# A change to a kernel

A Trainium2 kernel in raw Bass. Each change is traced through the code before it is run; then its result is given, and at the end why.

## The inputs

The reference program's inputs, by name, type and shape:

~~~text
x: float32 [2, 512, 128]
ctx_1024: float32 [2, 77, 128]
fside_BxSxS2_0: float32 [2, 512, 77]
mask_BxSxS2_ik1: int32 [2, 512, 77]
g_xattn: float32 [1]
g_ffn: float32 [1]
L0_xattn_wq_k: float32 [128, 128]
L0_xattn_wq_b: float32 [128]
L0_xattn_wk_k: float32 [128, 128]
L0_xattn_wk_b: float32 [128]
L0_xattn_wv_k: float32 [128, 128]
L0_xattn_wv_b: float32 [128]
L0_xattn_wo_k: float32 [128, 128]
L0_xattn_wo_b: float32 [128]
L0_ffn_ln_gamma: float32 [128]
L0_ffn_ln_beta: float32 [128]
L0_ffn_router_w: float32 [128, 8]
L0_ffn_gate_up_w: float32 [8, 128, 1024]
L0_ffn_down_w: float32 [8, 512, 128]
L0_ffn_shared_gate_up_w: float32 [128, 256]
L0_ffn_shared_down_w: float32 [128, 128]
~~~

## The kernel

This version passes the check below. Parts that the changes do not touch are left out, as marked.

~~~python
from contextlib import ExitStack
import concourse.bass as bass
from concourse import mybir
ALU = mybir.AluOpType
ACT = mybir.ActivationFunctionType
F32 = mybir.dt.float32
F32R = mybir.dt.float32r
BF16 = mybir.dt.bfloat16
I32 = mybir.dt.int32
U32 = mybir.dt.uint32
AX_X = mybir.AxisListType.X
def gated_block(nc, x, ctx_in, group_prob, mask, g_xattn, g_ffn, wq, bq, wk, bk, wv, bv, wo, bo,
                ln_gamma, ln_beta, router_w, gate_up_w, down_w, sh_gate_up_w, sh_down_w, out):
    P = 128
    B, S, D = x.shape
    S2 = ctx_in.shape[1]
    KP = S2 + S2 % 2
    H, DH = 16, D // 16
    G = 4
    HG = H // G
    TPB = S // P
    NT = B * TPB
    TOK = B * S
    E, F = down_w.shape[0], down_w.shape[1]
    FS = sh_down_w.shape[0]
    FC = F // P
    TOPK = 2
    PAIRS = TOPK * NT
    SLOT_TILES = TOK * TOPK // P + E - 1
    JC = SLOT_TILES + SLOT_TILES % 2
    EPS = 1e-5
    SP = 3 * P // G
    QSCALE = float(DH) ** -0.5
    assert D == P and FS == P and H == G * HG and HG * KP <= 512
    x_tiles = x.rearrange("b (t p) d -> p (b t) d", p=P)
    gp_tiles = group_prob.rearrange("b (t p) k -> p (b t) k", p=P)
    mask_tiles = mask.rearrange("b (t p) k -> p (b t) k", p=P)
    out_tiles = out.rearrange("b (t p) d -> p (b t) d", p=P)
    normed_dram = nc.dram_tensor("normed_rows", (TOK, D), F32, kind="Internal").ap()
    chosen_dram = nc.dram_tensor("chosen_rows", (TOPK * TOK + SLOT_TILES * P, D), F32, kind="Internal").ap()
    with ExitStack() as ctx:
        def sb(name, shape, dt=F32):
            return ctx.enter_context(nc.sbuf_tensor(name, shape, dt))
        attention = ExitStack()
        def at(name, shape, dt=F32):
            return attention.enter_context(nc.sbuf_tensor(name, shape, dt))
        def sem(name):
            return ctx.enter_context(nc.semaphore(name))
        quad = ctx.enter_context(nc.psum_tensor("banks0to3", [P, 4, 512], F32))
        bank = [quad[:, i, :] for i in range(4)] + \
            [ctx.enter_context(nc.psum_tensor(f"bank{i}", [P, 512], F32))[:] for i in range(4, 8)]
        x_sb = sb("x_sb", [P, NT, D])
        wo_sb = sb("wo_sb", [P, D])
        col_sb = sb("col_sb", [P, 2])
        gates_sb = sb("gates_sb", [P, 2])
# ... lines 56 to 60 left out
        ident = sb("ident", [P, P])
        ident_r = sb("ident_r", [P, P], F32R)
# ... lines 63 to 65 left out
        iota_i = sb("iota_i", [P, P], I32)
# ... lines 67 to 71 left out
        neghalf = sb("neghalf", [P, NT])
        z_sb = sb("z_sb", [P, NT, D])
        zT = sb("zT", [P, TOK])
        tanh_g = sb("tanh_g", [P, 2])
        xb = sb("xb", [P, NT, D])
        x1 = sb("x1", [P, NT, D])
        ctx_sb = at("ctx_sb", [S2, B, D])
        gp_sb = at("gp_sb", [P, NT, S2])
        mask_sb = at("mask_sb", [P, NT, S2], I32)
        wq_sb, wk_sb, wv_sb = (at(n, [P, D]) for n in ("wq_sb", "wk_sb", "wv_sb"))
        wq3 = at("wq3", [P, G, 3, P // G])
        wk3 = at("wk3", [P, G, 3, P // G])
        bq_sb = at("bq_sb", [SP, G])
        bk_sb = at("bk_sb", [SP, G])
        bv_sb = at("bv_sb", [S2, D])
        bo_sb = at("bo_sb", [P, D])
        part_i = at("part_i", [SP, HG], I32)
        part_b = at("part_b", [SP, HG], I32)
        headsel = at("headsel", [SP, HG])
        stats = at("stats", [P, NT, 6])
        meanvar = at("meanvar", [P, NT, 2])
        veps = at("veps", [P, NT])
        rstd = at("rstd", [P, NT])
        q_stack = at("q_stack", [SP, G, TOK], F32R)
        ctxT = at("ctxT", [P, B, S2])
        k_full = at("k_full", [SP, G, B, S2])
        k_hi = at("k_hi", [SP, G, B, S2], F32R)
        k_stack = at("k_stack", [SP, G, B, HG, KP], F32R)
        v_pad = at("v_pad", [S2, B, G, HG, HG, DH])
        neg = at("neg", [P, NT, S2])
        neg_hi = at("neg_hi", [P, NT, KP], F32R)
        neg_lo = at("neg_lo", [P, NT, KP], F32R)
        bo_g = at("bo_g", [P, D])
# ... lines 105 to 177 left out
        chosen = sb("chosen", [P, TOPK, NT, D])
        sum1 = xb
        result = x_sb
        names = """x_in0 x_in1 ctx_in kv_in q_in col_in bias_in gp_in mask_in small_in sh_in gate_in
            w_in const iota_s headsel_s ident_s identr_s
            stats_s mv_s veps_s rstd_s z_s zT_ps zT_sb q_ps qhi_s qlo_s
            ctxT_ps ctxT_sb wq3_s wk3_s k_ps kf_s khi_s klo_s ks_s kz_s v_ps vz_s v_s neg_s negz_s neghi_s neglo_s tanh_s bog_s xb_s hotr_s
            score_s max_s shift_s exp_s prob_s pt_ps pt_sb o_ps r_ps r_sb sum_s rsum_s rwide_s
            att_s y_ps x1_s st2_s mv2_s ve2_s rs2_s ve3_s rs3_s rr_s z2_s z2_out x2_ps x2_s
            log_ps dstep gap_s egap_s member_s rank_ps cnt_ps vals_s list_ps list_s expert_s
# ... lines 188 to 193 left out
        def _(sp):
            sp.dma_start(x_sb[:, 0:TPB, :], x_tiles[:, 0:TPB, :]).then_inc(s["x_in0"], 16)
            sp.dma_start(wq_sb[:], wq).then_inc(s["q_in"], 16)
            sp.dma_start(x_sb[:, TPB:NT, :], x_tiles[:, TPB:NT, :]).then_inc(s["x_in1"], 16)
            sp.dma_start(gp_sb[:], gp_tiles).then_inc(s["gp_in"], 16)
            sp.dma_start(wo_sb[:], wo).then_inc(s["small_in"], 16)
            sp.dma_start(router_sb[:], router_w).then_inc(s["small_in"], 16)
            sp.dma_start(shgu_sb[:], sh_gate_up_w).then_inc(s["sh_in"], 16)
            sp.dma_start(shdown_sb[:], sh_down_w).then_inc(s["sh_in"], 16)
            for e in range(E):
                sp.dma_start(gu_sb[:, e * 2 * F:(e + 1) * 2 * F], gate_up_w[e]).then_inc(s["w_in"], 16)
                sp.dma_start(down_sb[:, e * FC * D:(e + 1) * FC * D].rearrange("p (c d) -> p c d", c=FC),
                             down_w[e].rearrange("(c p) d -> p c d", p=P)).then_inc(s["w_in"], 16)
            sp.wait_ge(s["z2_s"], NT)
            sp.dma_start(normed_dram.rearrange("(t p) d -> p t d", p=P), z2[:]).then_inc(s["z2_out"], 16)
            sp.wait_ge(s["scat_s"], 16 * SLOT_TILES)
            sp.dma_start(chosen[:], chosen_dram[0:TOPK * TOK, :].rearrange("(k t p) d -> p k t d", k=TOPK, p=P))\
                .then_inc(s["chosen_s"], 16)
            sp.wait_ge(s["result_s"], 1)
            sp.dma_start(out_tiles, result[:]).then_inc(s["out_s"], 16)
            sp.wait_ge(s["out_s"], 16)
        @block.gpsimd
        def _(pool):
            pool.memset(neghalf[:], -0.5).then_inc(s["const"], 1)
            pool.memset(ident[:], 0.0).then_inc(s["const"], 1)
            pool.wait_ge(s["const"], 2)
            pool.affine_select(out=ident[:], in_=ident[:], compare_op=ALU.not_equal, fill=1.0, base=0,
                               pattern=[[-1, P]], channel_multiplier=1).then_inc(s["ident_s"], 1)
            pool.iota(part_i[:], [[0, HG]], base=0, channel_multiplier=1).then_inc(s["iota_s"], 1)
            pool.iota(iota_i[:], [[1, P]], base=0, channel_multiplier=0).then_inc(s["iota_s"], 1)
            pool.wait_ge(s["veps_s"], 1)
            pool.tensor_tensor(rstd[:], veps[:], neghalf[:], ALU.pow).then_inc(s["rstd_s"], 1)
            pool.memset(v_pad[:], 0.0).then_inc(s["vz_s"], 1)
            pool.memset(k_stack[:, :, :, :, S2:KP].bitcast(F32), 0.0).then_inc(s["kz_s"], 1)
            pool.iota(row_i[:], [[TOK, TOPK], [P, NT]], base=0, channel_multiplier=1).then_inc(s["iota_s"], 1)
            pool.iota(dump_i[:], [[P, JC]], base=TOPK * TOK, channel_multiplier=1).then_inc(s["iota_s"], 1)
            pool.memset(ones[:], 1.0).then_inc(s["const"], 1)
            pool.memset(earlier[:], 1.0).then_inc(s["const"], 1)
# ... lines 232 to 234 left out
                               pattern=[[1, P]], channel_multiplier=-1).then_inc(s["const"], 1)
            pool.affine_select(out=upto[:], in_=upto[:], compare_op=ALU.is_ge, fill=0.0, base=0,
                               pattern=[[1, E], [-1, E]], channel_multiplier=0).then_inc(s["const"], 1)
            pool.wait_ge(s["bog_s"], 1)
            pool.wait_ge(s["x_in0"], 16)
            pool.wait_ge(s["x_in1"], 16)
            pool.tensor_tensor(xb[:], x_sb[:], bo_g[:].rearrange("p (a d) -> p a d", a=1).to_broadcast([P, NT, D]),
                               ALU.add).then_inc(s["xb_s"], 1)
            pool.wait_ge(s["gp_in"], 16)
            for t in range(NT):
                u = t % 2
# ... lines 246 to 262 left out
            def scatter(j):
                pool.wait_ge(s["yy_s"], j + 1)
                pool.indirect_dma_start(chosen_dram, bass.IndirectOffsetOnAxis(ap=sidx[:, j:j + 1], axis=0),
                                        y_all[:, j, :], None).then_inc(s["scat_s"], 16)
# ... lines 267 to 272 left out
        @block.scalar
        def _(act):
            act.dma_start(ctx_sb[:], ctx_in.rearrange("b k d -> k b d")).then_inc(s["ctx_in"], 16)
            act.dma_start(wk_sb[:], wk).then_inc(s["kv_in"], 16)
            act.dma_start(wv_sb[:], wv).then_inc(s["kv_in"], 16)
            act.dma_start(bv_sb[:], bv.rearrange("(a d) -> a d", a=1).to_broadcast([S2, D])).then_inc(s["kv_in"], 16)
            for dst, v in ((bk_sb, bk), (bq_sb, bq)):
                for a in range(3):
                    with nc.allow_non_contiguous_dma(reason="a bias on the partitions of its rows"):
                        act.dma_start(dst[32 * a:32 * a + 32, :], v.rearrange("(g r) -> r g", g=G))\
                            .then_inc(s["bias_in"], 16)
            act.dma_start(mask_sb[:], mask_tiles).then_inc(s["mask_in"], 16)
            act.dma_start(gates_sb[:, 0:1], g_xattn.rearrange("(a d) -> a d", a=1).to_broadcast([P, 1])).then_inc(s["gate_in"], 16)
            act.dma_start(gates_sb[:, 1:2], g_ffn.rearrange("(a d) -> a d", a=1).to_broadcast([P, 1])).then_inc(s["gate_in"], 16)
            for n, v in enumerate((ln_gamma, ln_beta)):
                act.dma_start(col_sb[:, n:n + 1], v.rearrange("(d a) -> d a", a=1)).then_inc(s["col_in"], 16)
            act.dma_start(bo_sb[:], bo.rearrange("(a d) -> a d", a=1).to_broadcast([P, D])).then_inc(s["gate_in"], 16)
            def evac(dst, src):
                return act.activation(dst, src, ACT.Copy)
            def thrice(dst, src):
                return act.activation(dst[:], src[:].rearrange("p (g a r) -> p g a r", g=G, a=1)
                                      .to_broadcast([P, G, 3, P // G]), ACT.Copy)
            act.wait_ge(s["kv_in"], 48)
            thrice(wk3, wk_sb).then_inc(s["wk3_s"], 1)
            act.wait_ge(s["ctxT_ps"], 1)
            evac(ctxT[:], bank[2][:, 0:B * S2].rearrange("p (b k) -> p b k", b=B)).then_inc(s["ctxT_sb"], 1)
            act.wait_ge(s["q_in"], 16)
            thrice(wq3, wq_sb).then_inc(s["wq3_s"], 1)
            for b in range(B):
                act.wait_ge(s["zT_ps"], b + 1)
                evac(zT[:, b * S:(b + 1) * S], bank[4 + b]).then_inc(s["zT_sb"], 1)
                if b == 0:
                    act.wait_ge(s["bias_in"], 96)
                for g in range(G):
                    act.wait_ge(s["q_ps"], b * G + g + 1)
                    act.activation(q_stack[:, g, b * S:(b + 1) * S], bank[g][0:SP, :], ACT.Identity,
                                   bias=bq_sb[:, g:g + 1]).then_inc(s["qhi_s"], 1)
            act.wait_ge(s["gate_in"], 48)
            act.activation(tanh_g[:], gates_sb[:], ACT.Tanh).then_inc(s["tanh_s"], 1)
            def exp_tile(t):
                u = t % 2
                act.wait_ge(s["shift_s"], t + 1)
                if t >= 2:
                    act.wait_ge(s["prob_s"], t - 1)
                    act.wait_ge(s["sum_s"], t - 1)
                act.activation(expd[:, u], shifted[:, u], ACT.Exp).then_inc(s["exp_s"], 1)
            def back_tile(t):
                u = t % 2
                for i in range(HG):
                    act.wait_ge(s["pt_ps"], HG * t + i + 1)
                    if i == 0 and t >= 2:
                        act.wait_ge(s["o_ps"], t - 1)
                    evac(probT[0:S2, u, i], bank[4 + i % 2][0:S2, :].rearrange("p (g q) -> p g q", g=G))\
                        .then_inc(s["pt_sb"], 1)
                act.wait_ge(s["r_ps"], t + 1)
                if t >= 2:
                    act.wait_ge(s["att_s"], t - 1)
                evac(rsumT[:, u], bank[6 + u][:, P:2 * P]).then_inc(s["r_sb"], 1)
            for t in range(NT + 2):
                if t >= 2:
                    back_tile(t - 2)
                if t < NT:
                    exp_tile(t)
            for b in range(B):
                act.wait_ge(s["x2_ps"], b + 1)
                act.activation(x2T[:, b * S:(b + 1) * S], bank[b], ACT.Identity, bias=col_sb[:, 1:2],
                               scale=col_sb[:, 0:1]).then_inc(s["x2_s"], 1)
            act.wait_ge(s["gap_s"], 1)
            act.activation(egap[:], gap[:], ACT.Exp).then_inc(s["egap_s"], 1)
# ... lines 342 to 345 left out
            def silu_tile(j, u):
                act.wait_ge(s["clip_s"], j + 1)
                act.activation(silu[:, u], gate[:, u], ACT.Silu).then_inc(s["silu_s"], 1)
            def hidT_tile(j, u):
                act.wait_ge(s["hT_ps"], j + 1)
                evac(hidT[:, u], bank[6]).then_inc(s["hT_s"], 1)
            def y_tile(j, u):
                act.wait_ge(s["yy_ps"], j + 1)
                act.activation(y_all[:, bass.ds(j, 1), :].rearrange("p a d -> p (a d)"), bank[7][:, 0:D],
                               ACT.Copy, scale=wslot[:, bass.ds(j, 1)]).then_inc(s["yy_s"], 1)
# ... lines 356 to 372 left out
        def _(pe):
            pe.wait_ge(s["ident_s"], 1)
            pe.wait_ge(s["ctx_in"], 16)
            for b in range(B):
                m = pe.transpose(bank[2][:, b * S2:(b + 1) * S2], ctx_sb[:, b, :], ident[0:S2, 0:S2])
            m.then_inc(s["ctxT_ps"], 1)
            pe.wait_ge(s["ctxT_sb"], 1)
            pe.wait_ge(s["kv_in"], 48)
            pe.wait_ge(s["wk3_s"], 1)
            for g in range(G):
                m = pe.matmul(bank[4 + g // 2][0:SP, (g % 2) * B * S2:(g % 2 + 1) * B * S2],
                              wk3[:, g].rearrange("p a r -> p (a r)"),
                              ctxT[:].rearrange("p b k -> p (b k)"), start=True, stop=True)
            m.then_inc(s["k_ps"], 1)
            for b in range(B):
                m = pe.matmul(bank[6 + b][0:S2, 0:D], ctxT[:, b, :], wv_sb[:], start=True, stop=True)
            m.then_inc(s["v_ps"], 1)
            pe.wait_ge(s["kf_s"], 1)
            for b in range(B):
                pe.wait_ge(s["z_s"], TPB * (b + 1))
                for t in range(TPB):
                    m = pe.transpose(bank[4 + b][:, t * P:(t + 1) * P], z_sb[:, b * TPB + t, :], ident[:])
                m.then_inc(s["zT_ps"], 1)
            pe.wait_ge(s["wq3_s"], 1)
            for b in range(B):
                pe.wait_ge(s["zT_sb"], b + 1)
                for g in range(G):
                    if b > 0:
                        pe.wait_ge(s["qlo_s"], (b - 1) * G + g + 1)
                        pe.wait_ge(s["qhi_s"], (b - 1) * G + g + 1)
                    pe.matmul(bank[g][0:SP, :],
                              wq3[:, g].rearrange("p a r -> p (a r)"),
                              zT[:, b * S:(b + 1) * S], start=True, stop=True).then_inc(s["q_ps"], 1)
            def scores(t):
                b = t // TPB
                if t == 0:
                    pe.wait_ge(s["identr_s"], 1)
                    pe.wait_ge(s["neglo_s"], 1)
                    pe.wait_ge(s["neghi_s"], 1)
                    pe.wait_ge(s["negz_s"], 2)
                    pe.wait_ge(s["ks_s"], G)
                    pe.wait_ge(s["kz_s"], 1)
                    pe.wait_ge(s["qlo_s"], B * G)
                    pe.wait_ge(s["qhi_s"], B * G)
                else:
                    pe.wait_ge(s["shift_s"], t)
                for g in range(G):
                    dst = bank[g][:, 0:HG * KP]
                    for n, part in enumerate((neg_hi, neg_lo)):
                        pe.matmul(dst, ident_r[:], part[:, t:t + 1, :].to_broadcast([P, HG, KP]),
                                  start=(n == 0), stop=False)
                    m = pe.matmul(dst, q_stack[:, g, t * P:(t + 1) * P],
                                  k_stack[:, g, b].rearrange("p i k -> p (i k)"), start=False, stop=True)
                m.then_inc(s["score_s"], 1)
            def attend(t):
                b, u = t // TPB, t % 2
                pe.wait_ge(s["prob_s"], t + 1)
                if t == 0:
                    pe.wait_ge(s["zT_sb"], B)
                    pe.wait_ge(s["v_s"], B * HG)
                def turn(i):
                    k = HG * t + i
                    if k >= 2:
                        pe.wait_ge(s["pt_sb"], k - 1)
                    for g in range(G):
                        m = pe.transpose(bank[4 + i % 2][0:S2, g * P:(g + 1) * P], prob[:, u, G * g + i, :], ident[:])
                    m.then_inc(s["pt_ps"], 1)
                def weigh(i):
                    pe.wait_ge(s["pt_sb"], HG * t + i + 1)
                    if i == 0 and t >= 2:
                        pe.wait_ge(s["x1_s"], t - 1)
                    for g in range(G):
                        m = pe.matmul(bank[6 + u][32 * g:32 * g + 32, 0:P],
                                      v_pad[:, b, g, i].rearrange("p a d -> p (a d)"), probT[0:S2, u, i, g, :],
                                      start=(i == 0), stop=(i == HG - 1))
                    return m
                turn(0)
                turn(1)
                for i in range(HG):
                    m = weigh(i)
                    if i + 2 < HG:
                        turn(i + 2)
                m.then_inc(s["o_ps"], 1)
                pe.wait_ge(s["rwide_s"], t + 1)
                pe.transpose(bank[6 + u][:, P:2 * P], rsum_wide[:, u].rearrange("p h d -> p (h d)"), ident[:])\
                    .then_inc(s["r_ps"], 1)
            def project(t):
                pe.wait_ge(s["att_s"], t + 1)
                if t == 0:
                    pe.wait_ge(s["small_in"], 32)
                pe.matmul(bank[6 + t % 2][:, 2 * P:2 * P + D], attT[:, t % 2], wo_sb[:], start=True, stop=True).then_inc(s["y_ps"], 1)
            for t in range(NT + 3):
                if t < NT:
                    scores(t)
                if 2 <= t < NT + 2:
                    attend(t - 2)
                if t >= 3:
                    project(t - 3)
            for b in range(B):
                pe.wait_ge(s["z2_s"], TPB * (b + 1))
                for t in range(TPB):
                    m = pe.transpose(bank[b][:, t * P:(t + 1) * P], z2[:, b * TPB + t, :], ident[:])
# ... lines 475 to 570 left out
        def _(dve):
            steps = [0]
            def step(ins):
                steps[0] += 1
                ins.then_inc(s["dstep"], 1)
                dve.wait_ge(s["dstep"], steps[0])
            def layer_stats(b, src, st, mv, name_st):
                for t in range(b * TPB, (b + 1) * TPB):
                    dve.bn_stats(st[:, t, :], src[:, t, :]).then_inc(s[name_st], 1)
                for t in range(b * TPB, (b + 1) * TPB):
                    dve.wait_ge(s[name_st], t + 1)
                    dve.bn_aggr(mv[:, t, :], st[:, t, :]).then_inc(s["mv_s"], 1)
            for b in range(B):
                dve.wait_ge(s[f"x_in{b}"], 16)
                layer_stats(b, x_sb, stats, meanvar, "stats_s")
            dve.wait_ge(s["mv_s"], NT)
            dve.tensor_scalar(veps[:], meanvar[:, :, 1], EPS, None, ALU.add).then_inc(s["veps_s"], 1)
            dve.memset(neg_hi[:, :, S2:KP].bitcast(F32), 0.0).then_inc(s["negz_s"], 1)
            dve.memset(neg_lo[:, :, S2:KP].bitcast(F32), 0.0).then_inc(s["negz_s"], 1)
            dve.wait_ge(s["mask_in"], 16)
            step(dve.tensor_scalar(neg[:], mask_sb[:], -1.0, 1e9, ALU.add, ALU.mult))
            dve.tensor_copy(neg_hi[:, :, 0:S2], neg[:]).then_inc(s["neghi_s"], 1)
            dve.wait_ge(s["neghi_s"], 1)
            dve.tensor_tensor(neg_lo[:, :, 0:S2], neg[:], neg_hi[:, :, 0:S2].bitcast(F32), ALU.subtract)\
                .then_inc(s["neglo_s"], 1)
            dve.wait_ge(s["ident_s"], 1)
            dve.tensor_copy(ident_r[:], ident[:]).then_inc(s["identr_s"], 1)
            dve.wait_ge(s["rstd_s"], 1)
            for t in range(NT):
                dve.tensor_scalar(z_sb[:, t, :], x_sb[:, t, :], meanvar[:, t, 0:1], rstd[:, t:t + 1],
                                  ALU.subtract, ALU.mult).then_inc(s["z_s"], 1)
            dve.wait_ge(s["iota_s"], 2)
            step(dve.tensor_scalar(part_b[:], part_i[:], 3, HG - 1, ALU.logical_shift_right, ALU.bitwise_and))
            step(dve.tensor_tensor(headsel[:], part_b[:], iota_i[0:SP, 0:HG], ALU.is_equal))
            dve.wait_ge(s["k_ps"], 1)
            dve.wait_ge(s["bias_in"], 96)
            for g in range(G):
                m = dve.tensor_scalar(k_full[:, g], bank[4 + g // 2][0:SP, (g % 2) * B * S2:(g % 2 + 1) * B * S2]
                                      .rearrange("p (b k) -> p b k", b=B), bk_sb[:, g:g + 1], QSCALE,
                                      ALU.add, ALU.mult)
            m.then_inc(s["kf_s"], 1)
            dve.wait_ge(s["kf_s"], 1)
            low = slice(2 * P // G, SP)
            dve.tensor_copy(k_hi[low], k_full[low]).then_inc(s["khi_s"], 1)
            dve.wait_ge(s["khi_s"], 1)
            dve.tensor_tensor(k_full[low], k_full[low], k_hi[low].bitcast(F32), ALU.subtract).then_inc(s["klo_s"], 1)
            dve.wait_ge(s["klo_s"], 1)
            for g in range(G):
                for b in range(B):
                    m = dve.tensor_tensor(k_stack[:, g, b, :, 0:S2],
                                          k_full[:, g, b:b + 1, :].to_broadcast([SP, HG, S2]),
                                          headsel[:].rearrange("p (i a) -> p i a", a=1).to_broadcast([SP, HG, S2]),
                                          ALU.mult)
                m.then_inc(s["ks_s"], 1)
            dve.wait_ge(s["v_ps"], 1)
            dve.wait_ge(s["kv_in"], 48)
            dve.wait_ge(s["vz_s"], 1)
            for b in range(B):
                for i in range(HG):
                    dve.tensor_tensor(
                        v_pad[:, b, :, i, i, :],
                        bank[6 + b][0:S2, 0:D].rearrange("p (g i d) -> p g i d", g=G, i=HG)[:, :, i, :],
                        bv_sb[:].rearrange("p (g i d) -> p g i d", g=G, i=HG)[:, :, i, :], ALU.add)\
                        .then_inc(s["v_s"], 1)
            mid = slice(P // G, 2 * P // G)
            for b in range(B):
                for g in range(G):
                    dve.wait_ge(s["qhi_s"], b * G + g + 1)
                    q_mid = q_stack[mid, g, b * S:(b + 1) * S]
                    dve.scalar_tensor_tensor(out=q_mid, in0=bank[g][mid, :], scalar=bq_sb[mid, g:g + 1],
                                             in1=q_mid.bitcast(F32), op0=ALU.add, op1=ALU.subtract)\
                        .then_inc(s["qlo_s"], 1)
            dve.wait_ge(s["tanh_s"], 1)
            dve.wait_ge(s["gate_in"], 48)
            dve.tensor_scalar(bo_g[:], bo_sb[:], tanh_g[:, 0:1], None, ALU.mult).then_inc(s["bog_s"], 1)
            def soft_sum(t):
                u = t % 2
                dve.wait_ge(s["exp_s"], t + 1)
                dve.tensor_reduce(sums[:, u, :], expd[:, u], AX_X, ALU.add).then_inc(s["sum_s"], 1)
                dve.wait_ge(s["sum_s"], t + 1)
                dve.reciprocal(rsum[:, u, :], sums[:, u, :]).then_inc(s["rsum_s"], 1)
                dve.wait_ge(s["rsum_s"], t + 1)
                if t >= 2:
                    dve.wait_ge(s["r_ps"], t - 1)
                dve.tensor_copy(rsum_wide[:, u], rsum[:, u, :].rearrange("p (h a) -> p h a", a=1)
                                .to_broadcast([P, H, DH])).then_inc(s["rwide_s"], 1)
# ... lines 657 to 668 left out
            def stats_2(t):
                dve.wait_ge(s["x1_s"], t + 1)
                dve.bn_stats(stats2[:, t, :], x1[:, t, :]).then_inc(s["st2_s"], 1)
            score_view = quad[:, :, 0:HG * KP].rearrange("p g (i k) -> p g i k", i=HG)[:, :, :, 0:S2]
            def by_group(ap):
                return ap.rearrange("p (g i) k -> p g i k", g=G)
            for t in range(NT + 4):
# ... lines 676 to 681 left out
                if t < NT:
# ... lines 683 to 689 left out
                    dve.tensor_tensor(by_group(shifted[:, u]), score_view,
                                      by_group(top[:, u, :].rearrange("p (h a) -> p h a", a=1).to_broadcast([P, H, S2])),
                                      ALU.subtract).then_inc(s["shift_s"], 1)
                if 1 <= t < NT + 1:
                    soft_sum(t - 1)
            stats_2(NT - 1)
            for t in range(NT):
                dve.wait_ge(s["st2_s"], t + 1)
                dve.bn_aggr(meanvar2[:, t, :], stats2[:, t, :]).then_inc(s["mv2_s"], 1)
            dve.wait_ge(s["mv2_s"], NT)
            dve.tensor_scalar(veps2[:], meanvar2[:, :, 1], EPS, None, ALU.add).then_inc(s["ve2_s"], 1)
            dve.wait_ge(s["rs2_s"], 1)
            step(dve.tensor_tensor(rr[:], rstd2[:], rstd2[:], ALU.mult))
# ... lines 703 to 800 left out
            def rows_copy(j, u):
                dve.wait_ge(s["xgT_ps"], j + 1)
                if not isinstance(j, int) or j > 1:
                    dve.wait_ge(s["gu_ps"], (j - 1) * 2)
                dve.tensor_scalar(xgT[:, u], bank[0][:, 0:P], col_sb[:, 0:1], col_sb[:, 1:2], ALU.mult, ALU.add)\
                    .then_inc(s["xgT_s"], 1)
            def clip_tile(j, u):
                dve.wait_ge(s["gu_ps"], j * 2 + 1)
                if not isinstance(j, int) or j > 1:
                    dve.wait_ge(s["silu_s"], j - 1)
                dve.tensor_scalar(gate[:, u], bank[2 + u], -10.0, 10.0, ALU.max, ALU.min).then_inc(s["clip_s"], 1)
            def hid_tile(j, u):
                dve.wait_ge(s["silu_s"], j + 1)
                dve.wait_ge(s["gu_ps"], j * 2 + 2)
                if not isinstance(j, int) or j > 1:
                    dve.wait_ge(s["hT_ps"], j - 1)
                dve.tensor_tensor(hid[:, u], bank[4 + u], silu[:, u], ALU.mult).then_inc(s["hid_s"], 1)
            rows_copy(0, 0)
            rows_copy(1, 1)
            clip_tile(0, 0)
            hid_tile(0, 0)
# ... lines 822 to 835 left out
_INS = ['x', 'ctx_1024', 'fside_BxSxS2_0', 'mask_BxSxS2_ik1', 'g_xattn', 'g_ffn', 'L0_xattn_wq_k', 'L0_xattn_wq_b',
# ... lines 837 to 839 left out
def kernel(**inputs):
# ... lines 841 to 846 left out
    for name in _INS:
        a = _np.ascontiguousarray(inputs[name])
        arrays[f"in_{name}_dram"] = a
        args.append(nc.dram_tensor(f"in_{name}_dram", a.shape, _mybir.dt.from_np(a.dtype), kind="ExternalInput").ap())
    shape = inputs["x"].shape
    args.append(nc.dram_tensor("out_0_dram", shape, _mybir.dt.float32, kind="ExternalOutput").ap())
# ... lines 853 to 856 left out
~~~

## The check

Each version is built for the chip and then run in the instruction-level simulator with its race detector on. The run must end, and the outputs must be finite and agree with the reference within bounds. A version can fail by a data race, a semaphore race, a deadlock, NaN or inf, wrong values, a read of memory that it has not written, or a refusal by the build. The simulator fills memory that was never written with NaN and refuses most reads of bytes that still belong to an earlier tile. The race detector takes semaphore waits and drains, with what follows from them, as order. Queue order serves between TensorE's matmuls and transposes, except in the row-tile case below; on another engine it does not order a compute instruction's write after an earlier compute instruction's read, whatever the distance. It also counts as data races, when nothing orders them, two engines on one PSUM bank and 32-partition quadrant, reads included; two matmuls from different row tiles of one tiling mode into one bank and quadrant; and two Pool instructions in which different Q7 cores both read or both write the same 16 partitions, the cores being counted from each operand's start partition. A wait on an engine's compute instruction covers its earlier compute instructions. Most reads of SBUF or PSUM bytes last written under another tensor's name are refused, padding included.

## Change 1, to the kernel above

~~~diff
--- before.py
+++ after.py
@@ -30,6 +30,7 @@
     JC = SLOT_TILES + SLOT_TILES % 2
     EPS = 1e-5
     SP = 3 * P // G
+    QU = 2 * P
     QSCALE = float(DH) ** -0.5
     assert D == P and FS == P and H == G * HG and HG * KP <= 512
     x_tiles = x.rearrange("b (t p) d -> p (b t) d", p=P)
@@ -83,6 +84,7 @@
         wk3 = at("wk3", [P, G, 3, P // G])
         bq_sb = at("bq_sb", [SP, G])
         bk_sb = at("bk_sb", [SP, G])
+        bkq = at("bkq", [SP, G])
         bv_sb = at("bv_sb", [S2, D])
         bo_sb = at("bo_sb", [P, D])
         part_i = at("part_i", [SP, HG], I32)
@@ -178,10 +180,10 @@
         chosen = sb("chosen", [P, TOPK, NT, D])
         sum1 = xb
         result = x_sb
-        names = """x_in0 x_in1 ctx_in kv_in q_in col_in bias_in gp_in mask_in small_in sh_in gate_in
+        names = """x_in0 x_in1 ctx_in k_in v_in q_in col_in bias_in gp_in mask_in0 mask_in1 small_in sh_in gate_in
             w_in const iota_s headsel_s ident_s identr_s
             stats_s mv_s veps_s rstd_s z_s zT_ps zT_sb q_ps qhi_s qlo_s
-            ctxT_ps ctxT_sb wq3_s wk3_s k_ps kf_s khi_s klo_s ks_s kz_s v_ps vz_s v_s neg_s negz_s neghi_s neglo_s tanh_s bog_s xb_s hotr_s
+            ctxT_ps ctxT_sb wq3_s wk3_s k_ps bkq_s kf_s khi_s klo_s ks_s0 ks_s1 kz_s v_ps vz_s v_s neg_s0 neg_s1 neg1_s negz_s tanh_s bog_s xb_s hotr_s
             score_s max_s shift_s exp_s prob_s pt_ps pt_sb o_ps r_ps r_sb sum_s rsum_s rwide_s
             att_s y_ps x1_s st2_s mv2_s ve2_s rs2_s ve3_s rs3_s rr_s z2_s z2_out x2_ps x2_s
             log_ps dstep gap_s egap_s member_s rank_ps cnt_ps vals_s list_ps list_s expert_s
@@ -195,9 +197,21 @@
             sp.dma_start(x_sb[:, 0:TPB, :], x_tiles[:, 0:TPB, :]).then_inc(s["x_in0"], 16)
             sp.dma_start(wq_sb[:], wq).then_inc(s["q_in"], 16)
             sp.dma_start(x_sb[:, TPB:NT, :], x_tiles[:, TPB:NT, :]).then_inc(s["x_in1"], 16)
+            for b in range(B):
+                sp.dma_start(mask_sb[:, b * TPB:(b + 1) * TPB, :], mask_tiles[:, b * TPB:(b + 1) * TPB, :])\
+                    .then_inc(s[f"mask_in{b}"], 16)
+            sp.dma_start(wv_sb[:], wv).then_inc(s["v_in"], 16)
+            sp.dma_start(bv_sb[:], bv.rearrange("(a d) -> a d", a=1).to_broadcast([S2, D])).then_inc(s["v_in"], 16)
+            sp.dma_start(gates_sb[:, 0:1], g_xattn.rearrange("(a d) -> a d", a=1).to_broadcast([P, 1]))\
+                .then_inc(s["gate_in"], 16)
+            sp.dma_start(gates_sb[:, 1:2], g_ffn.rearrange("(a d) -> a d", a=1).to_broadcast([P, 1]))\
+                .then_inc(s["gate_in"], 16)
+            sp.dma_start(bo_sb[:], bo.rearrange("(a d) -> a d", a=1).to_broadcast([P, D])).then_inc(s["gate_in"], 16)
             sp.dma_start(gp_sb[:], gp_tiles).then_inc(s["gp_in"], 16)
             sp.dma_start(wo_sb[:], wo).then_inc(s["small_in"], 16)
             sp.dma_start(router_sb[:], router_w).then_inc(s["small_in"], 16)
+            for n, v in enumerate((ln_gamma, ln_beta)):
+                sp.dma_start(col_sb[:, n:n + 1], v.rearrange("(d a) -> d a", a=1)).then_inc(s["col_in"], 16)
             sp.dma_start(shgu_sb[:], sh_gate_up_w).then_inc(s["sh_in"], 16)
             sp.dma_start(shdown_sb[:], sh_down_w).then_inc(s["sh_in"], 16)
             for e in range(E):
@@ -221,10 +235,14 @@
                                pattern=[[-1, P]], channel_multiplier=1).then_inc(s["ident_s"], 1)
             pool.iota(part_i[:], [[0, HG]], base=0, channel_multiplier=1).then_inc(s["iota_s"], 1)
             pool.iota(iota_i[:], [[1, P]], base=0, channel_multiplier=0).then_inc(s["iota_s"], 1)
-            pool.wait_ge(s["veps_s"], 1)
-            pool.tensor_tensor(rstd[:], veps[:], neghalf[:], ALU.pow).then_inc(s["rstd_s"], 1)
+            for b in range(B):
+                half = slice(b * TPB, (b + 1) * TPB)
+                pool.wait_ge(s["veps_s"], b + 1)
+                pool.tensor_tensor(rstd[:, half], veps[:, half], neghalf[:, half], ALU.pow).then_inc(s["rstd_s"], 1)
+            pool.wait_ge(s["ident_s"], 1)
+            pool.tensor_copy(ident_r[:], ident[:]).then_inc(s["identr_s"], 1)
+            pool.memset(k_stack[:, :, :, :, S2:KP].bitcast(F32), 0.0).then_inc(s["kz_s"], 1)
             pool.memset(v_pad[:], 0.0).then_inc(s["vz_s"], 1)
-            pool.memset(k_stack[:, :, :, :, S2:KP].bitcast(F32), 0.0).then_inc(s["kz_s"], 1)
             pool.iota(row_i[:], [[TOK, TOPK], [P, NT]], base=0, channel_multiplier=1).then_inc(s["iota_s"], 1)
             pool.iota(dump_i[:], [[P, JC]], base=TOPK * TOK, channel_multiplier=1).then_inc(s["iota_s"], 1)
             pool.memset(ones[:], 1.0).then_inc(s["const"], 1)
@@ -235,6 +253,21 @@
                                pattern=[[1, P]], channel_multiplier=-1).then_inc(s["const"], 1)
             pool.affine_select(out=upto[:], in_=upto[:], compare_op=ALU.is_ge, fill=0.0, base=0,
                                pattern=[[1, E], [-1, E]], channel_multiplier=0).then_inc(s["const"], 1)
+            second = slice(TPB, NT)
+            pool.wait_ge(s["mask_in1"], 16)
+            pool.tensor_scalar(neg[:, second], mask_sb[:, second], -1.0, 1e9, ALU.add, ALU.mult).then_inc(s["neg1_s"], 1)
+            pool.wait_ge(s["neg1_s"], 1)
+            pool.tensor_copy(neg_hi[:, second, 0:S2], neg[:, second]).then_inc(s["neg_s1"], 1)
+            pool.wait_ge(s["neg_s1"], 1)
+            pool.tensor_tensor(neg_lo[:, second, 0:S2], neg[:, second], neg_hi[:, second, 0:S2].bitcast(F32),
+                               ALU.subtract).then_inc(s["neg_s1"], 1)
+            pool.wait_ge(s["klo_s"], 1)
+            pool.wait_ge(s["kf_s"], G)
+            pool.wait_ge(s["headsel_s"], 1)
+            for g in range(G):
+                pool.tensor_tensor(k_stack[:, g, 1, :, 0:S2], k_full[:, g, 1:2, :].to_broadcast([SP, HG, S2]),
+                                   headsel[:].rearrange("p (i a) -> p i a", a=1).to_broadcast([SP, HG, S2]),
+                                   ALU.mult).then_inc(s["ks_s1"], 1)
             pool.wait_ge(s["bog_s"], 1)
             pool.wait_ge(s["x_in0"], 16)
             pool.wait_ge(s["x_in1"], 16)
@@ -273,40 +306,40 @@
         @block.scalar
         def _(act):
             act.dma_start(ctx_sb[:], ctx_in.rearrange("b k d -> k b d")).then_inc(s["ctx_in"], 16)
-            act.dma_start(wk_sb[:], wk).then_inc(s["kv_in"], 16)
-            act.dma_start(wv_sb[:], wv).then_inc(s["kv_in"], 16)
-            act.dma_start(bv_sb[:], bv.rearrange("(a d) -> a d", a=1).to_broadcast([S2, D])).then_inc(s["kv_in"], 16)
+            act.dma_start(wk_sb[:], wk).then_inc(s["k_in"], 16)
             for dst, v in ((bk_sb, bk), (bq_sb, bq)):
                 for a in range(3):
                     with nc.allow_non_contiguous_dma(reason="a bias on the partitions of its rows"):
                         act.dma_start(dst[32 * a:32 * a + 32, :], v.rearrange("(g r) -> r g", g=G))\
                             .then_inc(s["bias_in"], 16)
-            act.dma_start(mask_sb[:], mask_tiles).then_inc(s["mask_in"], 16)
-            act.dma_start(gates_sb[:, 0:1], g_xattn.rearrange("(a d) -> a d", a=1).to_broadcast([P, 1])).then_inc(s["gate_in"], 16)
-            act.dma_start(gates_sb[:, 1:2], g_ffn.rearrange("(a d) -> a d", a=1).to_broadcast([P, 1])).then_inc(s["gate_in"], 16)
-            for n, v in enumerate((ln_gamma, ln_beta)):
-                act.dma_start(col_sb[:, n:n + 1], v.rearrange("(d a) -> d a", a=1)).then_inc(s["col_in"], 16)
-            act.dma_start(bo_sb[:], bo.rearrange("(a d) -> a d", a=1).to_broadcast([P, D])).then_inc(s["gate_in"], 16)
             def evac(dst, src):
                 return act.activation(dst, src, ACT.Copy)
             def thrice(dst, src):
                 return act.activation(dst[:], src[:].rearrange("p (g a r) -> p g a r", g=G, a=1)
                                       .to_broadcast([P, G, 3, P // G]), ACT.Copy)
-            act.wait_ge(s["kv_in"], 48)
+            act.wait_ge(s["k_in"], 16)
             thrice(wk3, wk_sb).then_inc(s["wk3_s"], 1)
             act.wait_ge(s["ctxT_ps"], 1)
-            evac(ctxT[:], bank[2][:, 0:B * S2].rearrange("p (b k) -> p b k", b=B)).then_inc(s["ctxT_sb"], 1)
+            evac(ctxT[:], bank[7][:, 0:B * S2].rearrange("p (b k) -> p b k", b=B)).then_inc(s["ctxT_sb"], 1)
             act.wait_ge(s["q_in"], 16)
             thrice(wq3, wq_sb).then_inc(s["wq3_s"], 1)
-            for b in range(B):
-                act.wait_ge(s["zT_ps"], b + 1)
-                evac(zT[:, b * S:(b + 1) * S], bank[4 + b]).then_inc(s["zT_sb"], 1)
-                if b == 0:
-                    act.wait_ge(s["bias_in"], 96)
+            act.wait_ge(s["zT_ps"], 1)
+            evac(zT[:, 0:S], bank[0]).then_inc(s["zT_sb"], 1)
+            act.wait_ge(s["bkq_s"], 1)
+            act.wait_ge(s["k_ps"], 1)
+            for g in range(G):
+                act.activation(k_full[:, g], bank[2 + g // 2][0:SP, (g % 2) * B * S2:(g % 2 + 1) * B * S2]
+                               .rearrange("p (b k) -> p b k", b=B), ACT.Identity, bias=bkq[:, g:g + 1], scale=QSCALE)\
+                    .then_inc(s["kf_s"], 1)
+            act.wait_ge(s["zT_ps"], 2)
+            evac(zT[:, S:2 * S], bank[1]).then_inc(s["zT_sb"], 1)
+            def q_round(n):
                 for g in range(G):
-                    act.wait_ge(s["q_ps"], b * G + g + 1)
-                    act.activation(q_stack[:, g, b * S:(b + 1) * S], bank[g][0:SP, :], ACT.Identity,
-                                   bias=bq_sb[:, g:g + 1]).then_inc(s["qhi_s"], 1)
+                    act.wait_ge(s["q_ps"], n * G + g + 1)
+                    act.activation(q_stack[:, g, n * QU:(n + 1) * QU], bank[4 + g][0:SP, 0:QU],
+                                   ACT.Identity, bias=bq_sb[:, g:g + 1]).then_inc(s["qhi_s"], 1)
+            act.wait_ge(s["bias_in"], 96)
+            q_round(0)
             act.wait_ge(s["gate_in"], 48)
             act.activation(tanh_g[:], gates_sb[:], ACT.Tanh).then_inc(s["tanh_s"], 1)
             def exp_tile(t):
@@ -329,6 +362,8 @@
                     act.wait_ge(s["att_s"], t - 1)
                 evac(rsumT[:, u], bank[6 + u][:, P:2 * P]).then_inc(s["r_sb"], 1)
             for t in range(NT + 2):
+                if t < TOK // QU - 1:
+                    q_round(t + 1)
                 if t >= 2:
                     back_tile(t - 2)
                 if t < NT:
@@ -374,47 +409,59 @@
             pe.wait_ge(s["ident_s"], 1)
             pe.wait_ge(s["ctx_in"], 16)
             for b in range(B):
-                m = pe.transpose(bank[2][:, b * S2:(b + 1) * S2], ctx_sb[:, b, :], ident[0:S2, 0:S2])
+                m = pe.transpose(bank[7][:, b * S2:(b + 1) * S2], ctx_sb[:, b, :], ident[0:S2, 0:S2])
             m.then_inc(s["ctxT_ps"], 1)
+            def rows_transposed(b):
+                pe.wait_ge(s["z_s"], TPB * (b + 1))
+                for t in range(TPB):
+                    m = pe.transpose(bank[b][:, t * P:(t + 1) * P], z_sb[:, b * TPB + t, :], ident[:])
+                m.then_inc(s["zT_ps"], 1)
+            rows_transposed(0)
             pe.wait_ge(s["ctxT_sb"], 1)
-            pe.wait_ge(s["kv_in"], 48)
             pe.wait_ge(s["wk3_s"], 1)
             for g in range(G):
-                m = pe.matmul(bank[4 + g // 2][0:SP, (g % 2) * B * S2:(g % 2 + 1) * B * S2],
+                m = pe.matmul(bank[2 + g // 2][0:SP, (g % 2) * B * S2:(g % 2 + 1) * B * S2],
                               wk3[:, g].rearrange("p a r -> p (a r)"),
                               ctxT[:].rearrange("p b k -> p (b k)"), start=True, stop=True)
             m.then_inc(s["k_ps"], 1)
-            for b in range(B):
-                m = pe.matmul(bank[6 + b][0:S2, 0:D], ctxT[:, b, :], wv_sb[:], start=True, stop=True)
-            m.then_inc(s["v_ps"], 1)
-            pe.wait_ge(s["kf_s"], 1)
-            for b in range(B):
-                pe.wait_ge(s["z_s"], TPB * (b + 1))
-                for t in range(TPB):
-                    m = pe.transpose(bank[4 + b][:, t * P:(t + 1) * P], z_sb[:, b * TPB + t, :], ident[:])
-                m.then_inc(s["zT_ps"], 1)
-            pe.wait_ge(s["wq3_s"], 1)
-            for b in range(B):
-                pe.wait_ge(s["zT_sb"], b + 1)
+            def queries(n):
+                if n == 0:
+                    pe.wait_ge(s["wq3_s"], 1)
                 for g in range(G):
-                    if b > 0:
-                        pe.wait_ge(s["qlo_s"], (b - 1) * G + g + 1)
-                        pe.wait_ge(s["qhi_s"], (b - 1) * G + g + 1)
-                    pe.matmul(bank[g][0:SP, :],
+                    if n >= 1:
+                        pe.wait_ge(s["qlo_s"], (n - 1) * G + g + 1)
+                        pe.wait_ge(s["qhi_s"], (n - 1) * G + g + 1)
+                    if g == 0:
+                        if n == 2:
+                            pe.wait_ge(s["v_s"], B * HG)
+                        pe.wait_ge(s["zT_sb"], n * QU // S + 1)
+                    pe.matmul(bank[4 + g][0:SP, 0:QU],
                               wq3[:, g].rearrange("p a r -> p (a r)"),
-                              zT[:, b * S:(b + 1) * S], start=True, stop=True).then_inc(s["q_ps"], 1)
+                              zT[:, n * QU:(n + 1) * QU], start=True, stop=True).then_inc(s["q_ps"], 1)
+            def values():
+                pe.wait_ge(s["v_in"], 32)
+                pe.wait_ge(s["qlo_s"], G + 1)
+                pe.wait_ge(s["qhi_s"], G + 1)
+                for b in range(B):
+                    m = pe.matmul(bank[4][0:S2, b * D:(b + 1) * D], ctxT[:, b, :], wv_sb[:], start=True, stop=True)
+                m.then_inc(s["v_ps"], 1)
+            queries(0)
+            rows_transposed(1)
             def scores(t):
                 b = t // TPB
                 if t == 0:
                     pe.wait_ge(s["identr_s"], 1)
-                    pe.wait_ge(s["neglo_s"], 1)
-                    pe.wait_ge(s["neghi_s"], 1)
                     pe.wait_ge(s["negz_s"], 2)
-                    pe.wait_ge(s["ks_s"], G)
                     pe.wait_ge(s["kz_s"], 1)
-                    pe.wait_ge(s["qlo_s"], B * G)
-                    pe.wait_ge(s["qhi_s"], B * G)
-                else:
+                    pe.wait_ge(s["kf_s"], G)
+                    pe.wait_ge(s["zT_sb"], B)
+                if t % TPB == 0:
+                    pe.wait_ge(s[f"neg_s{b}"], 2)
+                    pe.wait_ge(s[f"ks_s{b}"], G)
+                if t * P % QU == 0:
+                    pe.wait_ge(s["qlo_s"], (t * P // QU + 1) * G)
+                    pe.wait_ge(s["qhi_s"], (t * P // QU + 1) * G)
+                if t > 0:
                     pe.wait_ge(s["shift_s"], t)
                 for g in range(G):
                     dst = bank[g][:, 0:HG * KP]
@@ -428,8 +475,9 @@
                 b, u = t // TPB, t % 2
                 pe.wait_ge(s["prob_s"], t + 1)
                 if t == 0:
-                    pe.wait_ge(s["zT_sb"], B)
                     pe.wait_ge(s["v_s"], B * HG)
+                    pe.wait_ge(s["qlo_s"], TOK // QU * G)
+                    pe.wait_ge(s["qhi_s"], TOK // QU * G)
                 def turn(i):
                     k = HG * t + i
                     if k >= 2:
@@ -464,6 +512,10 @@
             for t in range(NT + 3):
                 if t < NT:
                     scores(t)
+                if t < TOK // QU - 1:
+                    queries(t + 1)
+                if t == 0:
+                    values()
                 if 2 <= t < NT + 2:
                     attend(t - 2)
                 if t >= 3:
@@ -574,75 +626,71 @@
                 steps[0] += 1
                 ins.then_inc(s["dstep"], 1)
                 dve.wait_ge(s["dstep"], steps[0])
-            def layer_stats(b, src, st, mv, name_st):
+            def layer_stats(b):
+                dve.wait_ge(s[f"x_in{b}"], 16)
+                tiles = range(b * TPB, (b + 1) * TPB)
+                for t in tiles:
+                    dve.bn_stats(stats[:, t, :], x_sb[:, t, :]).then_inc(s["stats_s"], 1)
+                for t in tiles:
+                    dve.wait_ge(s["stats_s"], t + 1)
+                    dve.bn_aggr(meanvar[:, t, :], stats[:, t, :]).then_inc(s["mv_s"], 1)
+                dve.wait_ge(s["mv_s"], TPB * (b + 1))
+                half = slice(b * TPB, (b + 1) * TPB)
+                dve.tensor_scalar(veps[:, half], meanvar[:, half, 1], EPS, None, ALU.add).then_inc(s["veps_s"], 1)
+            def normalised(b):
+                dve.wait_ge(s["rstd_s"], b + 1)
                 for t in range(b * TPB, (b + 1) * TPB):
-                    dve.bn_stats(st[:, t, :], src[:, t, :]).then_inc(s[name_st], 1)
-                for t in range(b * TPB, (b + 1) * TPB):
-                    dve.wait_ge(s[name_st], t + 1)
-                    dve.bn_aggr(mv[:, t, :], st[:, t, :]).then_inc(s["mv_s"], 1)
-            for b in range(B):
-                dve.wait_ge(s[f"x_in{b}"], 16)
-                layer_stats(b, x_sb, stats, meanvar, "stats_s")
-            dve.wait_ge(s["mv_s"], NT)
-            dve.tensor_scalar(veps[:], meanvar[:, :, 1], EPS, None, ALU.add).then_inc(s["veps_s"], 1)
+                    dve.tensor_scalar(z_sb[:, t, :], x_sb[:, t, :], meanvar[:, t, 0:1], rstd[:, t:t + 1],
+                                      ALU.subtract, ALU.mult).then_inc(s["z_s"], 1)
+            layer_stats(0)
+            layer_stats(1)
             dve.memset(neg_hi[:, :, S2:KP].bitcast(F32), 0.0).then_inc(s["negz_s"], 1)
             dve.memset(neg_lo[:, :, S2:KP].bitcast(F32), 0.0).then_inc(s["negz_s"], 1)
-            dve.wait_ge(s["mask_in"], 16)
-            step(dve.tensor_scalar(neg[:], mask_sb[:], -1.0, 1e9, ALU.add, ALU.mult))
-            dve.tensor_copy(neg_hi[:, :, 0:S2], neg[:]).then_inc(s["neghi_s"], 1)
-            dve.wait_ge(s["neghi_s"], 1)
-            dve.tensor_tensor(neg_lo[:, :, 0:S2], neg[:], neg_hi[:, :, 0:S2].bitcast(F32), ALU.subtract)\
-                .then_inc(s["neglo_s"], 1)
-            dve.wait_ge(s["ident_s"], 1)
-            dve.tensor_copy(ident_r[:], ident[:]).then_inc(s["identr_s"], 1)
-            dve.wait_ge(s["rstd_s"], 1)
-            for t in range(NT):
-                dve.tensor_scalar(z_sb[:, t, :], x_sb[:, t, :], meanvar[:, t, 0:1], rstd[:, t:t + 1],
-                                  ALU.subtract, ALU.mult).then_inc(s["z_s"], 1)
             dve.wait_ge(s["iota_s"], 2)
             step(dve.tensor_scalar(part_b[:], part_i[:], 3, HG - 1, ALU.logical_shift_right, ALU.bitwise_and))
-            step(dve.tensor_tensor(headsel[:], part_b[:], iota_i[0:SP, 0:HG], ALU.is_equal))
-            dve.wait_ge(s["k_ps"], 1)
+            dve.tensor_tensor(headsel[:], part_b[:], iota_i[0:SP, 0:HG], ALU.is_equal).then_inc(s["headsel_s"], 1)
+            normalised(0)
             dve.wait_ge(s["bias_in"], 96)
-            for g in range(G):
-                m = dve.tensor_scalar(k_full[:, g], bank[4 + g // 2][0:SP, (g % 2) * B * S2:(g % 2 + 1) * B * S2]
-                                      .rearrange("p (b k) -> p b k", b=B), bk_sb[:, g:g + 1], QSCALE,
-                                      ALU.add, ALU.mult)
-            m.then_inc(s["kf_s"], 1)
-            dve.wait_ge(s["kf_s"], 1)
+            dve.tensor_scalar(bkq[:], bk_sb[:], QSCALE, None, ALU.mult).then_inc(s["bkq_s"], 1)
+            dve.wait_ge(s["mask_in0"], 16)
+            first = slice(0, TPB)
+            step(dve.tensor_scalar(neg[:, first], mask_sb[:, first], -1.0, 1e9, ALU.add, ALU.mult))
+            dve.tensor_copy(neg_hi[:, first, 0:S2], neg[:, first]).then_inc(s["neg_s0"], 1)
+            dve.wait_ge(s["neg_s0"], 1)
+            dve.tensor_tensor(neg_lo[:, first, 0:S2], neg[:, first], neg_hi[:, first, 0:S2].bitcast(F32), ALU.subtract)\
+                .then_inc(s["neg_s0"], 1)
+            dve.wait_ge(s["kf_s"], G)
             low = slice(2 * P // G, SP)
             dve.tensor_copy(k_hi[low], k_full[low]).then_inc(s["khi_s"], 1)
             dve.wait_ge(s["khi_s"], 1)
             dve.tensor_tensor(k_full[low], k_full[low], k_hi[low].bitcast(F32), ALU.subtract).then_inc(s["klo_s"], 1)
             dve.wait_ge(s["klo_s"], 1)
+            dve.wait_ge(s["headsel_s"], 1)
             for g in range(G):
+                dve.tensor_tensor(k_stack[:, g, 0, :, 0:S2], k_full[:, g, 0:1, :].to_broadcast([SP, HG, S2]),
+                                  headsel[:].rearrange("p (i a) -> p i a", a=1).to_broadcast([SP, HG, S2]),
+                                  ALU.mult).then_inc(s["ks_s0"], 1)
+            normalised(1)
+            def q_low(n):
+                mid = slice(P // G, 2 * P // G)
+                for g in range(G):
+                    dve.wait_ge(s["qhi_s"], n * G + g + 1)
+                    q_mid = q_stack[mid, g, n * QU:(n + 1) * QU]
+                    dve.scalar_tensor_tensor(out=q_mid, in0=bank[4 + g][mid, 0:QU],
+                                             scalar=bq_sb[mid, g:g + 1], in1=q_mid.bitcast(F32), op0=ALU.add,
+                                             op1=ALU.subtract).then_inc(s["qlo_s"], 1)
+            def values_padded():
+                dve.wait_ge(s["v_ps"], 1)
+                dve.wait_ge(s["v_in"], 32)
+                dve.wait_ge(s["vz_s"], 1)
                 for b in range(B):
-                    m = dve.tensor_tensor(k_stack[:, g, b, :, 0:S2],
-                                          k_full[:, g, b:b + 1, :].to_broadcast([SP, HG, S2]),
-                                          headsel[:].rearrange("p (i a) -> p i a", a=1).to_broadcast([SP, HG, S2]),
-                                          ALU.mult)
-                m.then_inc(s["ks_s"], 1)
-            dve.wait_ge(s["v_ps"], 1)
-            dve.wait_ge(s["kv_in"], 48)
-            dve.wait_ge(s["vz_s"], 1)
-            for b in range(B):
-                for i in range(HG):
-                    dve.tensor_tensor(
-                        v_pad[:, b, :, i, i, :],
-                        bank[6 + b][0:S2, 0:D].rearrange("p (g i d) -> p g i d", g=G, i=HG)[:, :, i, :],
-                        bv_sb[:].rearrange("p (g i d) -> p g i d", g=G, i=HG)[:, :, i, :], ALU.add)\
-                        .then_inc(s["v_s"], 1)
-            mid = slice(P // G, 2 * P // G)
-            for b in range(B):
-                for g in range(G):
-                    dve.wait_ge(s["qhi_s"], b * G + g + 1)
-                    q_mid = q_stack[mid, g, b * S:(b + 1) * S]
-                    dve.scalar_tensor_tensor(out=q_mid, in0=bank[g][mid, :], scalar=bq_sb[mid, g:g + 1],
-                                             in1=q_mid.bitcast(F32), op0=ALU.add, op1=ALU.subtract)\
-                        .then_inc(s["qlo_s"], 1)
-            dve.wait_ge(s["tanh_s"], 1)
-            dve.wait_ge(s["gate_in"], 48)
-            dve.tensor_scalar(bo_g[:], bo_sb[:], tanh_g[:, 0:1], None, ALU.mult).then_inc(s["bog_s"], 1)
+                    for i in range(HG):
+                        dve.tensor_tensor(
+                            v_pad[:, b, :, i, i, :],
+                            bank[4][0:S2, b * D:(b + 1) * D].rearrange("p (g i d) -> p g i d", g=G, i=HG)[:, :, i, :],
+                            bv_sb[:].rearrange("p (g i d) -> p g i d", g=G, i=HG)[:, :, i, :], ALU.add)\
+                            .then_inc(s["v_s"], 1)
+            q_low(0)
             def soft_sum(t):
                 u = t % 2
                 dve.wait_ge(s["exp_s"], t + 1)
@@ -690,6 +738,13 @@
                     dve.tensor_tensor(by_group(shifted[:, u]), score_view,
                                       by_group(top[:, u, :].rearrange("p (h a) -> p h a", a=1).to_broadcast([P, H, S2])),
                                       ALU.subtract).then_inc(s["shift_s"], 1)
+                if t < TOK // QU - 1:
+                    q_low(t + 1)
+                if t == 0:
+                    values_padded()
+                    dve.wait_ge(s["tanh_s"], 1)
+                    dve.wait_ge(s["gate_in"], 48)
+                    dve.tensor_scalar(bo_g[:], bo_sb[:], tanh_g[:, 0:1], None, ALU.mult).then_inc(s["bog_s"], 1)
                 if 1 <= t < NT + 1:
                     soft_sum(t - 1)
             stats_2(NT - 1)
~~~

### Trace

1. The diff, in order.
- `QU = 2 * P` is 256. New `bkq` [96, 4] in the attention space.
- Names: `kv_in` splits into `k_in` and `v_in`, and `mask_in`, `ks_s` and `neg_s` split per batch. `bkq_s` and `neg1_s` are added.
- SP takes over the mask, wv, bv, gates, bo and ln loads.
- Pool: `rstd` in halves, `ident_r`, the pad memsets swapped, `neg`/`neg_hi`/`neg_lo` for tiles 4..7, and `k_stack` for batch 1.
- ACT: ctxT from bank 7, zT from banks 0 and 1, `k_full` from banks 2 and 3, and `q_round(n)` from banks 4..7.
- PE: `rows_transposed`, `queries(n)`, `values` (bank 4), with new waits in `scores` and `attend`.
- DVE: `layer_stats` and `normalised` per half, `bkq`, batch 0 of neg and `k_stack`, `q_low(n)`, `values_padded`.

2. Sizes. B = 2, and each bank of 512 columns holds S, so TPB = 4, NT = 8, TOK = 1024. TOK // QU = 4, so the rounds are n = 0..3. `HG * KP <= 512` gives S2 <= 128, so `2*B*S2` fits a bank. `bkq` adds 16 bytes per partition.

3. DMA counts. `k_in` has 1 DMA against a wait of 16. `v_in` has 2 against 32. `bias_in` has 6 against 96. `gate_in` has 3 against 48. `mask_in0` and `mask_in1` have one each against 16. Every wait on a shared semaphore asks for the full sum in this list, which fits the Trainium skill's DMA page, since intermediate counts say nothing about which bytes landed. PE lost its `kv_in` wait before the k matmuls. They read `wk3`, guarded by `wk3_s`; wv is guarded in `values` by `v_in` 32.

4. Layer norm halves. DVE `layer_stats(0)` waits `mv_s` 4 and writes veps[0:4] with `veps_s` 1; `layer_stats(1)` waits `mv_s` 8 and makes it 2. Pool waits b + 1 and writes the same half of rstd. `neghalf` was covered by `const` 2. `normalised(b)` waits `rstd_s` b + 1. While Pool reads half 0, DVE writes half 1, which is other bytes. The `z_s` values of 4 and 8 match `TPB * (b + 1)`.

5. Does Pool read `ident` before its affine_select lands? `pool.wait_ge(s["ident_s"], 1)` stands before `tensor_copy(ident_r...)`, so the select has completed. All Pool operands here start at partition 0, so each core keeps its own 16 partitions. None of the operands is in PSUM.

6. Keys. ACT computes QSCALE * psum + bkq, with bkq = bk * QSCALE, equal to the old (psum + bk) * QSCALE. `bkq_s` follows the `bias_in` 96 wait. PE writes banks 2 and 3, then `k_ps`; ACT raises `kf_s` to 4. DVE waits 4, copies rows 64..95 to k_hi, waits `khi_s`, subtracts in place, and waits `klo_s`. Pool waits `klo_s`, `kf_s` G and `headsel_s` before reading k_full and headsel. DVE also waits `headsel_s`. Pool writes batch 1 in columns 0:S2 and DVE batch 0, with the pads apart, so no bytes are shared. The pad memset has its own `kz_s`, waited in `scores(0)`.

7. Mask terms. DVE handles tiles 0..3: `step`, `neg_s0` to 1, wait, then 2. Pool handles 4..7: `neg1_s`, then `neg_s1` to 1, wait, then 2. `scores(0)` waits `neg_s0` 2 and `ks_s0` 4; `scores(4)` waits `neg_s1` 2 and `ks_s1` 4. Each of these semaphores is raised by one engine. The second increment of each neg semaphore follows a wait on the first, so no wait is met by a stray increment.

8. Banks before the scores. Bank 7 holds ctxT; PE waits `ctxT_sb` 1 before the k matmuls and therefore before `queries(0)` with g = 3. Bank 0 is read by ACT (`zT_sb` 1), bank 1 by ACT (`zT_sb` 2), banks 2 and 3 by ACT (`kf_s` 4). `scores(0)` waits `kf_s` G and `zT_sb` B before writing banks 0..3.

9. Query rounds by hand.
- n = 0: PE waits `zT_sb` 1 and writes banks 4..7 (`q_ps` 1..4). ACT evacuates (`qhi_s` 1..4), and DVE subtracts after each `qhi_s` (`qlo_s` 1..4).
- n = 1: group g waits both at g + 1 before its bank is overwritten; `zT_sb` needs 256 // 512 + 1 = 1.
- n = 2: waits 5..8, `zT_sb` 2, columns 512..767.
- n = 3: waits 9..12, `zT_sb` 2.

ACT and DVE never read one of these banks together, because DVE waits for that group's `qhi_s`. The score waits are 4 at t = 0, 8 at t = 2, 12 at t = 4 and 16 at t = 6. Tile 2 starts at column 256, round 1, so the thresholds fit. The in-place `q_mid` of a later round touches other columns than a score matmul reads.

10. Is bank 4 safe around `values`? It is issued after `queries(1)` and waits `qlo_s` 5 and `qhi_s` 5, which are exactly the readers of round 1, g = 0. The two matmuls write columns 0:128 and 128:256 with no accumulation across matmuls, so the second `start` clearing bits over the bank costs nothing. DVE reads after `v_ps`. `queries(2)`, g = 0, waits `v_s` 8, and `values_padded` makes 2 * 4 = 8 increments.

11. `attend(0)` writes banks 4..6. It waits `v_s` 8, `qlo_s` 16 and `qhi_s` 16, so all query readers are finished. `queries(3)` is earlier in PE order.

12. Is there a cycle at the start? ACT waits `zT_ps` 2 before `q_round(0)`. `zT_ps` 2 needs `z_s` 8 from `normalised(1)`, which follows `kf_s` 4 on DVE. `kf_s` comes from ACT before that wait. PE's `queries(0)` needs only `zT_sb` 1 and `wq3_s`, so it is not held by `q_round`. Nothing closes a loop.

13. Is there a cycle in the tile loop?
- t = 0: PE scores(0), queries(1), values. ACT q_round(1), exp(0). DVE shift(0), q_low(1), values_padded, bo_g. `tanh_s` comes after `q_round(0)`, before the ACT loop. `vz_s` comes from Pool ahead of its klo wait.
- t = 1: scores(1), queries(2) after `v_s` 8; ACT q_round(2); DVE shift(1), q_low(2), soft_sum(0), whose `exp_s` 1 precedes q_round(2) on ACT.
- t = 2: scores(2), queries(3), attend(0). ACT q_round(3), back_tile(0). DVE shift(2), q_low(3) reaches 16 and frees attend(0).

14. One dependence rests on lines left out: calls in 676 to 681 (normalise, residual, stats) stand ahead of q_low(3) in DVE iteration 2. A wait there on attend(0) would close a loop. The loop runs to NT + 4, `stats_2(NT - 1)` follows it, and PE projects t - 3. These suggest that the first normalise is at t = 3, but the printed lines do not settle it.

15. Pool progress. Its waits on `mask_in1`, `klo_s`, `kf_s` and `headsel_s` depend on nothing later in Pool order: of Pool, DVE needs `rstd_s` and `iota_s` work only, and `normalised(1)` uses rstd raised earlier. Then `bog_s` comes from DVE at t = 0, which needs scores(0): `identr_s` and `kz_s` are both raised before Pool's wait on `mask_in1`. scores(4) needs `ks_s1`, issued before the probability loop. The chain closes without a cycle.

16. Weighing. No printed wait is short. The riskiest new access is the value product in bank 4 between two query rounds, closed by `pe.wait_ge(s["qlo_s"], G + 1)` before and `pe.wait_ge(s["v_s"], B * HG)` after. The leftover risk is a deadlock from the unseen head of the DVE loop, or F32R writes from Pool being treated otherwise. The forecast is a pass.

Verdict before the run: it passes the check (chance of passing: 86 in 100).

### Result

The version failed with a data race.

~~~text
RaceCondition: Single-core race (core 0)
READ(col_sb) without proper synchronization with prior op WRITE(col_sb) that updates col_in to 32, but this READ only waited on col_in >= 0. The prior op is SDMA packets on HWDGE queue of SP (qSPDynamicHW) engines 0,1,2,3,4,5,6,7,8,9,10,11,12,13,14,15 (#14 on engine 0).
Prior Instruction I-66 :  SP DMACopy out=[dt.float32@col_sb_set+1:[[2, 128], [1, 1]]] in=[dt.float32@in_L0_ffn_ln_beta_dram_set:[[1, 128], [1, 1]]] queue=qSPDynamicHW mode=Copy oob_is_err=True cce_op=AluOpType.bypass single_packet=False ant_dge_precooked=True  update:S[col_in]+=16
Current Instruction I-528 : ACT Activation wait:S[x2_ps]>=1 out=[dt.float32@zT_set:[[1024, 128], [1, 512]]] in=[dt.float32@banks0to3_set:[[2048, 128], [1, 512]], dt.float32@col_sb_set+1:[[2, 128], [1, 1]], dt.float32@col_sb_set:[[2, 128], [1, 1]], 0] func=ActivationFunctionType.Identity  update:S[x2_s]++1
~~~

## Trying a fix

The message says that ACT's activation I-528, which waits for `x2_ps` 1, reads `col_sb` with no wait on `col_in`. The write is SP's load of beta, I-66, which takes `col_in` to 32. No printed line waits on `col_in`. Before the change ACT issued both column loads ahead of the `bo` load on one queue, so ACT's `gate_in` 48 likely covered them through that later load's completion. The change moved them to SP, behind all three `gate_in` loads, so 48 covers them no longer. ACT needs `col_in` 32, two loads of 16, before its first `x2T` activation. A wait there keeps the new load order. DVE reads the same columns in `rows_copy`; its own wait before `rr` spares reliance on left-out lines.

~~~diff
--- before.py
+++ after.py
@@ -369,4 +369,5 @@
                 if t < NT:
                     exp_tile(t)
+            act.wait_ge(s["col_in"], 32)
             for b in range(B):
                 act.wait_ge(s["x2_ps"], b + 1)
@@ -755,4 +756,5 @@
             dve.tensor_scalar(veps2[:], meanvar2[:, :, 1], EPS, None, ALU.add).then_inc(s["ve2_s"], 1)
             dve.wait_ge(s["rs2_s"], 1)
+            dve.wait_ge(s["col_in"], 32)
             step(dve.tensor_tensor(rr[:], rstd2[:], rstd2[:], ALU.mult))
             step(dve.tensor_tensor(rr[:], rr[:], meanvar2[:, :, 1], ALU.mult))
~~~

Both column loads add 16 to `col_in`, so 32 means that gamma and beta have landed before ACT or DVE reads them. SP issues these loads before its first wait, so neither new wait can close a cycle. No space or bank changes. The remaining risk is a second fault in the later phase, where left-out lines might also have leaned on the old load order. A pass is likely. Chance of passing: 88 in 100.

The patched version passed the check.

The run confirms that with both waits in place no race is left under the check; it was not run on a chip. The ACT wait cures the reported fault and keeps the change's load order. The DVE wait was not tested alone, so the run does not show that it was needed; it holds DVE earlier than its printed reader `rows_copy`, and just ahead of `rows_copy(0, 0)` would also do if no left-out DVE line reads `col_sb` before that. "ACT's `gate_in` 48 likely covered them" needs no left-out line: the printed queue order shows it.

## Why change 1 failed

By the Trainium skill's DMA page, each engine's semaphore increment lands only after that engine's earlier writes. These 128-partition copies use all 16 engines, so before the change the `bo` load's increments also vouched for both `col_sb` loads.

A chip run of the failing version is thus open to stale scale or bias. The long attention phase before the read makes a bad value improbable, but nothing forbids it (not run).

The trace in hindsight. Step 3 left the gap, by omission and not by a false count. It says "Every wait on a shared semaphore asks for the full sum", having listed `k_in`, `v_in`, `bias_in`, `gate_in` and the two mask semaphores. It checked waits that exist and never asked which load has none. Step 1 had recorded that SP takes over the "ln loads", yet no later step visited `col_sb`.

Asking what had covered `scale=col_sb[:, 0:1]` would have led to the removed ACT lines and their order.

Step 16's "No printed wait is short" is true only of waits that are present. It ranked an unseen deadlock and F32R writes from Pool as the leftover risks, above a wait that was missing; the patched version met neither. The query-round and key counts of steps 6 to 11 recount correctly.

To carry over. When a DMA moves to another queue or to a new place in one, find every reader of its destination and the wait that covers it. If that wait is on a later DMA of the old queue and covers the load by queue order alone, it still does so only if that DMA stays behind the load in the same queue and posts its increment on every engine that the load uses.
